# A change to a kernel

A Trainium2 kernel in Tile for eight cores. Each change is traced through the code before it is run; then its result is given, and at the end why.

## The inputs

From the reference program:

~~~python
kernel_name = 'mk_seq_preln_d2_jaxref_r8_714adf'
~~~

The reference program's inputs, by name, type and shape, before any split over the cores:

~~~text
L0_attn_x: bfloat16 [8, 512, 128]
L0_attn_w_in: bfloat16 [128, 128]
L0_attn_log_lambda: bfloat16 [128]
L0_attn_w_out: bfloat16 [128, 128]
L0_attn_D_skip: bfloat16 [128]
L0_attn_ln1_g: bfloat16 [128]
L0_attn_ln1_b: bfloat16 [128]
L0_attn_ln2_g: bfloat16 [128]
L0_attn_ln2_b: bfloat16 [128]
L0_attn_w1: bfloat16 [256, 128]
L0_attn_b1: bfloat16 [256]
L0_attn_w2: bfloat16 [128, 256]
L0_attn_b2: bfloat16 [128]
L0_ffn_router_w: bfloat16 [8, 128]
L0_ffn_w1: bfloat16 [8, 256, 128]
L0_ffn_w2: bfloat16 [8, 128, 256]
L1_attn_Wq: bfloat16 [128, 128]
L1_attn_Wk: bfloat16 [128, 128]
L1_attn_Wv: bfloat16 [128, 128]
L1_attn_Wo: bfloat16 [128, 128]
L1_ffn_gate_w: bfloat16 [128, 8]
L1_ffn_bias: bfloat16 [8]
L1_ffn_up_w: bfloat16 [8, 128, 512]
L1_ffn_up_b: bfloat16 [8, 512]
L1_ffn_down_w: bfloat16 [8, 512, 128]
L1_ffn_down_b: bfloat16 [8, 128]
L1_ffn_sw_up: bfloat16 [128, 512]
L1_ffn_sb_up: bfloat16 [512]
L1_ffn_sw_down: bfloat16 [512, 128]
L1_ffn_sb_down: bfloat16 [128]
~~~

## The kernel

This version passes the check below. Parts that the changes do not touch are left out, as marked.

~~~python
import concourse.bass as bass
from concourse import mybir
from concourse.replica_groups import get_cc_xor_peer_info
F32 = mybir.dt.float32
BF = mybir.dt.bfloat16
AF = mybir.ActivationFunctionType
OP = mybir.AluOpType
AX = mybir.AxisListType
PSUM = bass.MemoryType.PSUM
EPS = 1e-5
LNEXP = "natural_log_exp_and_others"
GELU = "gelu_and_others"
def input_shard_spec():
    return {"L0_attn_x": (("core_a", "core_b", "hbm"), None, None)}
def kernel(tc, ins, outs):
    body(tc, ins, outs)
def body(tc, ins, outs):
    nc = tc.nc
    out = outs[0]
    ENG = mybir.EngineType
    md = tc.manual_schedule(engines={ENG.Activation, ENG.SP, ENG.PE, ENG.DVE})
    md.__enter__()
    mc = tc.manual_schedule(engines={ENG.Pool})
    mc.__enter__()
    T = 512
    NT = 4
    with (
        tc.tile_pool(name="const", bufs=1) as cp,
        tc.tile_pool(name="act", bufs=1) as ap,
        tc.tile_pool(name="work", bufs=2) as wp,
    ):
        x_nat = cp.tile([128, NT, 128], BF, name="x_nat")
        wa = cp.tile([128, 6, 128], BF, name="wa")
        fw1T = cp.tile([128, 1, 2048], BF, name="fw1T")
        fw2T = cp.tile([128, 2, 1024], BF, name="fw2T")
        upw = cp.tile([128, 9, 512], BF, name="upw")
        dww = cp.tile([128, 9, 4, 128], BF, name="dww")
# ... lines 38 to 42 left out
        wq4 = cp.tile([128, 4, 128], BF, name="wq4")
# ... lines 44 to 48 left out
        ubc = cp.tile([128, 9, 512], BF, name="ubc")
        nc.sync.dma_start(ubc[:, 8, :], ins["L1_ffn_sw_up"][:][0:1, :].to_broadcast([128, 512]))
        nc.sync.dma_start(ubc[:, 0:8, :], ins["L1_ffn_up_w"][:][:, 0:1, :].rearrange("e h i -> h e i").to_broadcast([128, 8, 512]))
        nc.sync.dma_start(dww[:, 8, :, :], ins["L1_ffn_sw_down"][:].rearrange("(c p) h -> p c h", p=128))
        nc.sync.dma_start(upw[:, 0:8, :], ins["L1_ffn_up_w"][:].rearrange("e h i -> h e i"))
        nc.sync.dma_start(dww[:, 0:8, :, :].rearrange("p e c h -> p (e c) h"), ins["L1_ffn_down_w"][:].rearrange("e (c p) h -> p (e c) h", p=128))
        vca = cp.tile([128, 4], BF, name="vca")
        vcb = cp.tile([128, 4], BF, name="vcb")
        def col(eng, tl, i, nme, w=1):
            eng.dma_start(tl[:, i:i + w], ins[nme][:].rearrange("(w d) -> d w", w=w), allow_slow_non_contiguous=True)
        col(nc.scalar, vca, 0, "L0_attn_ln1_g")
        col(nc.scalar, vca, 1, "L0_attn_ln1_b")
        nc.scalar.preload_act_table_set(LNEXP)
        eps1 = cp.tile([128, 1], F32, name="eps1")
        nc.vector.memset(eps1[:], EPS)
        eps2 = cp.tile([128, 1], F32, name="eps2")
        nc.vector.memset(eps2[:], EPS * EPS / (1 + EPS))
        wz = cp.tile([128, 128], BF, name="wz")
        nc.vector.memset(wz[:], 0.0)
        ident = cp.tile([128, 128], BF, name="ident")
        nc.gpsimd.memset(ident[:], 0.0)
        nc.gpsimd.affine_select(ident[:], ident[:], [[-1, 128]], OP.not_equal, 1.0, base=0, channel_multiplier=1)
        col(nc.gpsimd, vca, 2, "L0_attn_log_lambda")
        col(nc.gpsimd, vca, 3, "L0_attn_D_skip")
        col(nc.gpsimd, vcb, 0, "L0_attn_ln2_g")
        col(nc.gpsimd, vcb, 1, "L0_attn_ln2_b")
        lmn = cp.tile([128, 2], F32, name="lmn")
        nc.gpsimd.tensor_scalar(lmn[:, 0:1], vca[:, 2:3], 0.0, None, OP.min)
        nc.gpsimd.tensor_scalar(lmn[:, 1:2], vca[:, 2:3], -1.0, 0.0, OP.mult, OP.min)
        col(nc.gpsimd, vcb, 2, "L0_attn_b1", 2)
        b2r = cp.tile([1, 128], BF, name="b2r")
        nc.gpsimd.dma_start(b2r[:], ins["L0_attn_b2"][:].rearrange("(o d) -> o d", o=1))
        ones = cp.tile([1, 128], BF, name="ones")
        nc.vector.memset(ones[:], 1.0)
        vrow = cp.tile([8, 128], BF, name="vrow")
        nc.gpsimd.dma_start(vrow[:], ins["L0_ffn_router_w"][:])
        gw = cp.tile([128, 8], BF, name="gw")
        nc.gpsimd.dma_start(gw[:], ins["L1_ffn_gate_w"][:])
        gwb = cp.tile([128, 8], BF, name="gwb")
        nc.gpsimd.dma_start(gwb[:], ins["L1_ffn_gate_w"][:][0:1, :].to_broadcast([128, 8]))
        gbias = cp.tile([1, 8], BF, name="gbias")
        nc.gpsimd.dma_start(gbias[:], ins["L1_ffn_bias"][:].rearrange("(o d) -> o d", o=1))
        dbias = cp.tile([9, 128], BF, name="dbias")
        nc.gpsimd.dma_start(dbias[0:8, :], ins["L1_ffn_down_b"][:])
        nc.gpsimd.dma_start(dbias[8:9, :], ins["L1_ffn_sb_down"][:].rearrange("(o d) -> o d", o=1))
        cmask = cp.tile([128, 128], BF, name="cmask")
        nc.gpsimd.memset(cmask[:], 0.0)
        nc.gpsimd.affine_select(cmask[:], cmask[:], [[-1, 128]], OP.is_ge, -1e30, base=0, channel_multiplier=1)
        VA = ap.tile([128, NT, 16, 9], BF, name="VA")
        nc.gpsimd.memset(VA[:], 1.0)
        gm = cp.tile([128, 4], BF, name="gm")
# ... lines 100 to 102 left out
        nhalf = cp.tile([128, 1], F32, name="nhalf")
        nc.gpsimd.memset(nhalf[:], -0.5)
        vc = cp.tile([128, 8], F32, name="vc")
        g1, b1l, lgl, Dsk, g2 = (vc[:, i:i + 1] for i in range(5))
        def stats(srcs, nme):
            n = len(srcs)
            st = wp.tile([128, n, 6], F32, name="st_" + nme)
            mv = wp.tile([128, n, 2], F32, name="mv_" + nme)
            for i, s in enumerate(srcs):
                nc.vector.bn_stats(st[:, i, :], s)
                nc.vector.bn_aggr(mv[:, i, :], st[:, i, :])
            return mv
        def rstd(mv, n, nme, eps=None):
            r = wp.tile([128, n], F32, name="r_" + nme)
            nc.scalar.activation(r[:], mv[:, :, 1], AF.Ln, bias=(eps or eps1)[:])
            nc.scalar.activation(r[:], r[:], AF.Exp, scale=-0.5)
            return r
        def norm(dst, src, mv, r, i, eng=None):
            (eng or nc.vector).tensor_scalar(dst, src, mv[:, i, 0:1], r[:, i:i + 1], OP.subtract, OP.mult)
        rwT = cp.tile([128, 8], BF, name="rwT")
        wqT = cp.tile([128, 4, 128], BF, name="wqT")
        wkm = cp.tile([128, 4, 128], BF, name="wkm")
        nc.gpsimd.memset(wkm[:], 0.0)
        z1T = ap.tile([128, T], BF, name="z1T")
        acc = ap.tile([128, NT, 128], F32, name="acc")
        waT = cp.tile([128, 6, 128], BF, name="waT")
        with tc.tile_pool(name="psA", bufs=1, space=PSUM) as pa:
            def pt(shape=None, dt=F32):
                return pa.tile(shape or [128, 512], dt, name="pa", tag="pa", bufs=4)
            wt2 = pa.tile([128, 1024], BF, name="wt2")
            wmt = pa.tile([128, 512], F32, name="wm")
            def fl(n):
                for _ in range(n):
                    nc.tensor.matmul(wmt[:, 0:128], wz[:], wz[:], start=True, stop=True, skip_group_check=True)
            H = (0, 1)
            zr = ap.tile([128, NT, 128], BF, name="zr")
            z0 = ap.tile([128, NT, 128], BF, name="z0")
            st0 = wp.tile([128, NT, 6], F32, name="st0")
            mv0 = wp.tile([128, NT, 2], F32, name="mv0")
            r2 = wp.tile([128, NT], F32, name="r2")
            r1 = wp.tile([128, NT], F32, name="r1")
            g1p = cp.tile([128, 1], F32, name="g1p")
            dgD = cp.tile([128, 128], BF, name="dgD")
            nmr = cp.tile([128, NT], F32, name="nmr")
            lsum = cp.tile([128, 1], F32, name="lsum")
            lam2 = cp.tile([128, 2], F32, name="lam2")
            woT = cp.tile([128, 128], BF, name="woT")
            w1g = cp.tile([128, 2, 128], BF, name="w1g")
            b1p = cp.tile([128, 2], F32, name="b1p")
# ... lines 152 to 155 left out
            for h in H:
                for t in (2 * h, 2 * h + 1):
                    nc.vector.bn_stats(st0[:, t, :], x_nat[:, t, :])
                for t in (2 * h, 2 * h + 1):
                    nc.vector.bn_aggr(mv0[:, t, :], st0[:, t, :])
                hs = slice(2 * h, 2 * h + 2)
                nc.scalar.activation(r2[:, hs], mv0[:, hs, 1], AF.Ln, bias=eps2[:])
                if h == 0:
# ... lines 164 to 167 left out
            nc.vector.tensor_copy(vc[:, 0:4], vca[:])
            nc.vector.tensor_scalar(g1p[:], vca[:, 0:1], float((1 + EPS) ** -0.5), None, OP.mult)
            nc.vector.tensor_add(lsum[:], lmn[:, 0:1], lmn[:, 1:2])
            zps = []
# ... lines 172 to 175 left out
            for h in H:
                zp = pt([128, 1024], BF)
                for i in range(2):
# ... lines 179 to 182 left out
                    if t == 1:
                        nc.vector.tensor_scalar(lam2[:], lmn[:], lsum[:], None, OP.mult)
                    nc.tensor.transpose(zp[:, i * 128:(i + 1) * 128], zr[:, t, :], ident[:])
                    fl(1)
                zps.append(zp)
            nc.vector.tensor_copy(waT[:, 0, :], wt1[:, 0:128])
            nc.vector.scalar_tensor_tensor(nmr[:], mv0[:, :, 0], -1.0, r1[:], OP.mult, OP.mult)
            nc.vector.tensor_scalar(woT[:], wt1[:, 128:256], lam2[:, 1:2], None, OP.mult)
            nc.vector.tensor_scalar(dgD[:], ident[:], Dsk, None, OP.mult)
            us = []
            for h in H:
                u = ap.tile([128, 256], BF, name="u%d" % h)
                nc.scalar.activation(u[:], zps[h][:, 0:256], AF.Identity, bias=b1l, scale=g1p[:])
                us.append(u)
            hps = [pa.tile([128, 4, 128], F32, name="hp", tag="hp", bufs=2) for _ in H]
            ys = []
            prev = 0.0
            for h in H:
                up = pt()
                nc.tensor.matmul(up[:, 0:256], waT[:, 0, :], us[h][:], start=True, stop=True)
                y = ap.tile([128, 256], BF, name="ys%d" % h)
                nc.vector.tensor_tensor_scan(y[:], lam2[:, 0:1].to_broadcast([128, 256]), up[:, 0:256], prev, OP.mult, OP.add)
                prev = y[:, 255:256]
                ys.append(y)
                if h == 0:
                    fl(2)
# ... lines 209 to 216 left out
            mvh = [wp.tile([128, 2, 2], F32, name="mvh%d" % h) for h in H]
            sth = [wp.tile([128, 2, 6], F32, name="sth%d" % h) for h in H]
            rh = [wp.tile([128, 2], F32, name="rh%d" % h) for h in H]
            for h in H:
                hp = hps[h]
                for i in range(2):
                    sl = slice(i * 128, (i + 1) * 128)
                    nc.tensor.matmul(hp[:, i, :], us[h][:, sl], dgD[:], start=i == 0, stop=False, skip_group_check=True)
                nc.tensor.matmul(hp[:, 0:2, :], ident[:], z0[:, 2 * h:2 * h + 2, :], start=False, stop=False, skip_group_check=True)
                if h == 0:
                    fl(2)
                for i in range(2):
                    sl = slice(i * 128, (i + 1) * 128)
                    nc.tensor.matmul(hp[:, i, :], ys[h][:, sl], woT[:], start=False, stop=True, skip_group_check=True)
                for i in range(2):
                    nc.vector.bn_stats(sth[h][:, i, :], hp[:, i, :])
# ... lines 233 to 251 left out
            for h in H:
                h2 = ap.tile([128, 2, 128], BF, name="h2%d" % h)
# ... lines 254 to 260 left out
                h2T = ap.tile([128, 256], BF, name="h2T%d" % h)
# ... lines 262 to 264 left out
            for h in H:
                hid = [ap.tile([128, 256], BF, name="hid%d%d" % (h, c)) for c in range(2)]
# ... lines 267 to 276 left out
            for h in H:
# ... lines 278 to 280 left out
                stz = wp.tile([128, 2, 6], F32, name="stz%d" % h)
                mv = wp.tile([128, 2, 2], F32, name="mvz%d" % h)
# ... lines 283 to 291 left out
            for h in H:
                z1 = ap.tile([128, 2, 128], BF, name="z1%d" % h)
# ... lines 294 to 305 left out
        def stats_mv(h, nme):
            return (wp.tile([128, 2, 6], F32, name="st_%s%d" % (nme, h)), wp.tile([128, 2, 2], F32, name="mv_%s%d" % (nme, h)))
        with tc.tile_pool(name="psB", bufs=1, space=PSUM, reuse_waits="tile") as pb:
            def p2():
                return pb.tile([128, 2, 512], F32, name="p2", tag="p2", bufs=3)
            def p1(dt=F32):
                return pb.tile([128, 512] if dt == F32 else [128, 1024], dt, name="p1", tag="p1", bufs=2)
            hps, yps = [], {}
            def b_up(e):
                hp = p2()
                for h in range(2) if e == 0 else ():
                    for c in range(2):
                        nc.tensor.matmul(hp[:, c, h * 256:(h + 1) * 256], fw1T[:, 0, c * 128:(c + 1) * 128], z1T[:, h * 256:(h + 1) * 256],
                                         start=True, stop=True)
                for c in range(2) if e else ():
                    nc.tensor.matmul(hp[:, c, :], fw1T[:, 0, e * 256 + c * 128:e * 256 + (c + 1) * 128], z1T[:], start=True, stop=True)
                hps.append(hp)
            def b_down(e):
                ha = wp.tile([128, 2, T], BF, name="ha", bufs=3)
                nc.scalar.activation(ha[:], hps[e][:], AF.Gelu)
                yp = p1()
                for t in range(NT):
                    for c in range(2):
                        nc.tensor.matmul(yp[:, t * 128:(t + 1) * 128], ha[:, c, t * 128:(t + 1) * 128],
                                         fw2T[:, c, e * 128:(e + 1) * 128], start=c == 0, stop=c == 1)
                yps[e] = yp
            def b_add(e, ts):
                for t in ts:
                    nc.vector.scalar_tensor_tensor(acc[:, t, :], yps[e][:, t * 128:(t + 1) * 128], gate[:, t, e:e + 1], acc[:, t, :], OP.mult, OP.add)
# ... lines 335 to 338 left out
            lg = ap.tile([128, NT, 8], F32, name="lg")
            nc.vector.tensor_copy(lg[:].rearrange("p a b -> p (a b)"), lgp[:, 0:32])
            b_up(1)
            mx = ap.tile([128, NT, 8], F32, name="mx")
            for t in range(NT):
                nc.vector.max(mx[:, t, :], lg[:, t, :])
            m12 = ap.tile([128, NT], F32, name="m12")
            nc.vector.tensor_add(m12[:], mx[:, :, 0], mx[:, :, 1])
            mk = ap.tile([128, NT, 8], F32, name="mk")
            nc.vector.tensor_tensor(mk[:], lg[:], mx[:, :, 1:2].to_broadcast([128, NT, 8]), OP.is_ge)
            dl = ap.tile([128, NT, 8], F32, name="dl")
            nc.vector.scalar_tensor_tensor(dl[:], m12[:].unsqueeze(2).to_broadcast([128, NT, 8]), -0.5, lg[:], OP.mult, OP.add)
            tg = ap.tile([128, NT, 8], F32, name="tg")
            gate = ap.tile([128, NT, 8], F32, name="gate")
# ... lines 353 to 363 left out
            def statc(h):
                st, mv = stats_mv(h, "c")
                for i in range(2):
                    nc.vector.bn_stats(st[:, i, :], acc[:, 2 * h + i, :])
                for i in range(2):
                    nc.vector.bn_aggr(mv[:, i, :], st[:, i, :])
                mvs.append(mv)
# ... lines 371 to 378 left out
            z2n = [ap.tile([128, 128], BF, name="z2n%d" % t) for t in range(NT)]
# ... lines 380 to 383 left out
        x3 = ap.tile([128, NT, 128], F32, name="x3")
        z3h = [ap.tile([128, 256], BF, name="z3h%d" % h) for h in range(2)]
        evd = [nc.dram_tensor("evd%d" % h, [7, 2, 128, 128], BF) for h in range(2)]
        zts = [ap.tile([128, 128], BF, name="zts%d" % t) for t in range(NT)]
        for t in range(NT):
            nc.gpsimd.memset(zts[t][:, 0:1], 1.0)
        gwd = cp.tile([128, 8], F32, name="gwd")
        gwh = cp.tile([128, 8], BF, name="gwh")
        gwl = cp.tile([128, 8], BF, name="gwl")
# ... lines 393 to 401 left out
        with tc.tile_pool(name="psM", bufs=1, space=PSUM, reuse_waits="tile") as pmm:
            def pm(dt=F32):
                return pmm.tile([128, 512] if dt == F32 else [128, 1024], dt, name="pm", tag="pm", bufs=1)
            def po():
                return pmm.tile([128, 512], F32, name="po", tag="po", bufs=1)
            psS = tc.tile_pool(name="psS", bufs=1, space=PSUM, reuse_waits="tile")
            pc = psS.__enter__()
            def psu():
                return pc.tile([128, 2, 512], F32, name="psu", tag="psu", bufs=3)
            AC, VC = nc.scalar.copy, nc.vector.tensor_copy
            z2h = [ap.tile([128, 256], BF, name="z2h%d" % h) for h in range(2)]
            QT = [ap.tile([128, 256], BF, name="QT%d" % h) for h in range(2)]
            KT = ap.tile([128, 4, T], BF, name="KT")
            def z2T(h, eng):
                zp = pm(BF)
                for i in range(2):
                    nc.tensor.transpose(zp[:, i * 128:(i + 1) * 128], z2n[2 * h + i][:], ident[:])
                eng(z2h[h][:], zp[:, 0:256])
            def q_mm(h, dst):
                nc.tensor.matmul(dst, wqT[:, 0, :], z2h[h][:], start=True, stop=True)
            def k_mm(h, a, dst):
                for i in range(2):
                    nc.tensor.matmul(dst[:, i * 256:(i + 1) * 256], wkm[:, 2 * a + i, :], z2h[h][:], start=True, stop=True)
            def v_mm(h, dst):
                for i in range(2):
                    nc.tensor.matmul(dst[:, i * 128:(i + 1) * 128], z2h[h][:, i * 128:(i + 1) * 128], wqT[:, 2, :], start=True, stop=True)
            def q_cp(h, src):
                nc.vector.tensor_scalar(QT[h][:], src, float(8 ** -0.5), None, OP.mult)
            def k_cp(h, a, src, eng):
                eng(KT[:, 2 * a:2 * a + 2, h * 256:(h + 1) * 256], src.rearrange("p (i w) -> p i w", i=2))
            def v_cp(h, src, eng):
                eng(VA[:, 2 * h:2 * h + 2, :, 0:8], src.rearrange("p (t h d) -> p t h d", t=2, h=16))
            QM = {t: ap.tile([128, 4, 128], BF, name="QM%d" % t) for t in range(NT)}
            def q_mask(t):
                nc.gpsimd.tensor_tensor(QM[t][:], QT[t // 2][:, (t % 2) * 128:(t % 2 + 1) * 128].unsqueeze(1).to_broadcast([128, 4, 128]),
                                        gm[:].unsqueeze(2).to_broadcast([128, 4, 128]), OP.mult)
# ... lines 438 to 454 left out
            rs.append(rstd(mvs[1], 2, "c1"))
            k_cp(0, 1, k1[:, 0, :], AC)
            v_cp(0, vp[:, 0:256], AC)
            for t in (2, 3):
                norm(z2n[t][:], acc[:, t, :], mvs[1], rs[1], t - 2)
            pts = {}
            sk = [0]
            hooks = {}
            tl = {}
            def units(qt):
                W = (qt + 1) * 128
                hpb = 512 // W
                nb = 4 // hpb
                nm = wp.tile([128, 16], F32, name="nm")
                nm0 = wp.tile([128, 16], F32, name="nm0", bufs=1)
                P = wp.tile([128, 16, W], BF, name="P%d" % qt, bufs=1)
                PT = wp.tile([128, 16 * (qt + 1), 128], BF, name="PT%d" % qt, bufs=1)
                pts[qt] = PT
                for b in range(nb):
                    n4 = 4 * hpb
                    for a in range(2):
                        if qt == 2:
                            for g in range(2):
                                gg = 2 * a + g
                                p = b * 4 + gg
                                sv = ps1()[:, 0:W]
                                nc.tensor.matmul(sv, QM[qt][:, gg, :], KT[:, b, 0:W], start=True, stop=False, skip_group_check=True)
                                nc.tensor.matmul(sv[:, W - 128:W], ident[:], cmask[:], start=False, stop=True, skip_group_check=True)
                                nc.vector.tensor_reduce(nm[:, p:p + 1], sv, AX.X, OP.max, negate=True)
                                nc.scalar.activation(P[:, p, :], sv, AF.Exp, bias=nm[:, p:p + 1])
                            after(qt, b, a, P, PT, n4)
                            continue
                        first = sk[0] == 0
                        if first:
                            svs = [u.rearrange("p (i w) -> p i w", w=W) for u in (s0, s1)]
                        else:
                            sv = psu()[:, :, 0:hpb * W].rearrange("p g (i w) -> p g i w", w=W)
                            svs = [sv[:, g] for g in range(2)]
                        for g in range(2):
                            gg = 2 * a + g
                            gs = slice(32 * gg, 32 * gg + 32)
                            for i in range(hpb):
                                if first:
                                    nc.tensor.matmul(svs[g][:, i, :], QT[0][gs, 128:256], KT[gs, b * hpb + i, 0:W],
                                                     start=i == 0, stop=False, skip_group_check=True, tile_position=(32 * gg, 0))
                                else:
                                    nc.tensor.matmul(svs[g][:, i, :], QM[qt][:, gg, :], KT[:, b * hpb + i, 0:W], start=i == 0, stop=False, skip_group_check=True)
                            nc.tensor.matmul(svs[g][:, :, W - 128:W], ident[:], cmask[:].unsqueeze(1).to_broadcast([128, hpb, 128]),
                                             start=False, stop=True, skip_group_check=True)
                        p0 = (b * 4 + 2 * a) * hpb
                        if not first:
                            nc.vector.tensor_reduce(nm[:, p0:p0 + 2 * hpb].rearrange("p (g i) -> p g i", g=2), sv, AX.X, OP.max, negate=True)
                        for g in range(2):
                            nmx = nm0 if first and g else nm
                            if first:
                                nc.vector.tensor_reduce(nmx[:, g * hpb:(g + 1) * hpb], svs[g], AX.X, OP.max, negate=True)
                            for i in range(hpb):
                                p = p0 + g * hpb + i
                                nc.scalar.activation(P[:, p, :], svs[g][:, i, :], AF.Exp, bias=nmx[:, p:p + 1])
                        after(qt, b, a, P, PT, n4)
            def after(qt, b, a, P, PT, n4):
                if a == 1:
                    nc.sync.dma_start_transpose(PT[:, b * n4 * (qt + 1):(b + 1) * n4 * (qt + 1), :],
                                                P[:, b * n4:(b + 1) * n4, :].rearrange("p h w -> p (h w)"))
                for hk in hooks.get(sk[0], []):
                    hk()
                sk[0] += 1
            def warm(tile_, n):
                for _ in range(n):
                    nc.tensor.matmul(tile_[:], ident[:], KT[:, 0, :], start=True, stop=True, skip_group_check=True)
            def tPV(qt, b, dst=None):
                hpb = 512 // ((qt + 1) * 128)
                PT = pts[qt]
                if b == 0:
                    tl["o", qt] = dst or po()
                o = tl["o", qt]
                for g in range(4):
                    for i in range(hpb):
                        p = (b * 4 + g) * hpb + i
                        h = 4 * g + b * hpb + i
                        for kt in range(qt + 1):
                            nc.tensor.matmul(o[:, h * 9:h * 9 + 9], PT[:, p * (qt + 1) + kt, :], VA[:, kt, h, :],
                                             start=b == 0 and g == 0 and i == 0 and kt == 0, stop=kt == qt, skip_group_check=True)
            def tN(qt):
                ov = tl["o", qt][:, 0:144].rearrange("p (h d) -> p h d", h=16)
                rc = wp.tile([128, 16], F32, name="rc")
                nc.vector.reciprocal(rc[:], ov[:, :, 8])
                on = wp.tile([128, 16, 8], BF, name="on")
                nc.vector.tensor_mul(on[:], ov[:, :, 0:8], rc[:].unsqueeze(2).to_broadcast([128, 16, 8]))
                tl["on", qt] = on
            def tT(qt, eng=None):
                op_ = pm(BF)
                nc.tensor.transpose(op_[:, 0:128], tl["on", qt][:].rearrange("p h d -> p (h d)"), ident[:])
                oT = wp.tile([128, 128], BF, name="oT")
                (eng or VC)(oT[:], op_[:, 0:128])
                tl["oT", qt] = oT
            def tX(qt, act=False, split=False):
                wo = pm()
                nc.tensor.matmul(wo[:, 0:128], tl["oT", qt][:], wqT[:, 3, :], start=True, stop=True)
                nc.vector.tensor_add(x3[:, qt, :], acc[:, qt, :], wo[:, 0:128])
                mv = stats([x3[:, qt, :]], "t")
                zt = zts[qt]
                if act:
                    r = rstd(mv, 1, "t")
                    tl["n", qt] = lambda: norm(zt[:, 1:128], x3[:, qt, 1:128], mv, r, 0)
                    return
                r = wp.tile([128, 1], F32, name="r_t2")
                nc.gpsimd.tensor_scalar(r[:], mv[:, 0, 1:2], EPS, None, OP.add)
                nc.gpsimd.tensor_tensor(r[:], r[:], nhalf[:], OP.pow)
                tl["n", qt] = lambda: norm(zt[:, 1:128], x3[:, qt, 1:128], mv, r, 0, None if split else nc.gpsimd)
                if not split:
                    tl["n", qt]()
            TL = [[1, 3], [0, 2]]
            WHERE = {t: (h, i) for h in range(2) for i, t in enumerate(TL[h])}
            def tZ(qt):
                h, i = WHERE[qt]
                zq = pm(BF)
                nc.tensor.transpose(zq[:, 0:128], zts[qt][:], ident[:])
                nc.vector.tensor_copy(z3h[h][:, i * 128:(i + 1) * 128], zq[:, 0:128])
            h1 = {}
            def h1b():
                h1["qv"], h1["k"] = po(), pm()
                q_mm(1, h1["qv"][:, 0:256])
                k_mm(1, 0, h1["k"][:])
                q_cp(1, h1["qv"][:, 0:256])
                q_mask(3)
                q_mask(0)
                q_mask(2)
                k_cp(1, 0, h1["k"][:], AC)
            def h1c():
                k = pm()
                k_mm(1, 1, k[:])
                k_cp(1, 1, k[:], VC)
            def h1d():
                v_mm(1, h1["qv"][:, 256:512])
                v_cp(1, h1["qv"][:, 256:512], VC)
            hooks.update({
                0: [lambda: z2T(1, VC)],
                1: [h1b],
                3: [h1c],
                4: [h1d],
                8: [lambda: tPV(1, 0)],
                9: [lambda: tPV(1, 1)],
                12: [lambda: tN(1)],
                13: [lambda: tT(1), lambda: tPV(3, 0), lambda: tPV(3, 1)],
                14: [lambda: tX(1), lambda: tPV(3, 2)],
                15: [lambda: tPV(3, 3)],
                16: [lambda: tN(3), lambda: tZ(1)],
                17: [lambda: tT(3, AC)],
                19: [lambda: tX(3, True)],
                20: [lambda: tl["n", 3](), lambda: warm(pm(), 4)],
                21: [lambda: tZ(3), lambda: tPV(2, 0), lambda: warm(pm(), 4)],
            })
            for qt in (1, 3, 0):
                units(qt)
            psS.__exit__(None, None, None)
            psS = tc.tile_pool(name="psT", bufs=1, space=PSUM, reuse_waits="tile")
            pc1 = psS.__enter__()
            def ps1():
                return pc1.tile([128, 512], F32, name="ps1", tag="ps1", bufs=6)
            units(2)
            nc.scalar.preload_act_table_set(GELU)
            psS.__exit__(None, None, None)
            psD = tc.tile_pool(name="psD", bufs=1, space=PSUM, reuse_waits="tile")
            pd = psD.__enter__()
            def d2():
                return pd.tile([128, 2, 512], F32, name="d2", tag="d2", bufs=2)
            def d1():
                return pd.tile([128, 512], F32, name="d1", tag="d1", bufs=2)
            mines = [ap.tile([128, 128], BF, name="mine%d" % t) for t in range(NT)]
            ORDERS = [[0, 1, 2, 8, 3, 4, 5, 6, 7], [0, 1, 2, 3, 4, 5, 6, 7, 8]]
            st = [{}, {}]
            def router(h):
                z3 = z3h[h]
                w9 = wp.tile([128, 2, 9], BF, name="w9")
                nc.gpsimd.memset(w9[:], 1.0)
                lgp = pm()
                for t in range(2):
                    nc.tensor.matmul(lgp[:, t * 8:t * 8 + 8], z3[:, t * 128:(t + 1) * 128], gwh[:], start=True, stop=False)
                    nc.tensor.matmul(lgp[:, t * 8:t * 8 + 8], z3[:, t * 128:(t + 1) * 128], gwl[:], start=False, stop=True)
                sc = wp.tile([128, 2, 8], F32, name="sc")
                nc.scalar.activation(sc[:].rearrange("p a b -> p (a b)"), lgp[:, 0:16], AF.Tanh, scale=0.5)
                yield
                nc.vector.tensor_scalar(sc[:], sc[:], 0.5, 0.5, OP.mult, OP.add)
                yield
                mx2 = wp.tile([128, 2, 8], F32, name="mx2")
                for t in range(2):
                    nc.vector.max(mx2[:, t, :], sc[:, t, :])
                yield
                den = wp.tile([128, 2, 1], F32, name="den")
                nc.vector.scalar_tensor_tensor(den[:], mx2[:, :, 0:1], 1e-6, mx2[:, :, 1:2], OP.add, OP.add)
                yield
                nc.vector.reciprocal(den[:], den[:])
                yield
                scd = wp.tile([128, 2, 8], F32, name="scd")
                nc.vector.tensor_mul(scd[:], sc[:], den[:].to_broadcast([128, 2, 8]))
                yield
                w2g = wp.tile([128, 2, 8], F32, name="w2g")
                for t in range(2):
                    nc.vector.scalar_tensor_tensor(w2g[:, t, :], sc[:, t, :], mx2[:, t, 1:2], scd[:, t, :], OP.is_ge, OP.mult)
                st[h]["w2g"] = w2g
                st[h]["acc2"] = wp.tile([128, 2, 128], F32, name="acc2")
                yield
                nc.vector.tensor_copy(w9[:, :, 0:8], w2g[:])
                st[h]["w9"] = w9
            def routerT(h):
                wtb = pm(BF)
                for t in range(2):
                    nc.tensor.transpose(wtb[0:9, t * 128:(t + 1) * 128], st[h]["w9"][:, t, :], ident[:])
                wT = wp.tile([9, 256], BF, name="wT")
                st[h]["wT"] = wT
                nc.vector.tensor_copy(wT[:], wtb[0:9, 0:256])
            gens = []
            def step(n=1):
                for _ in range(n):
                    if gens:
                        try:
                            next(gens[0])
                        except StopIteration:
                            gens.pop(0)
            def d_up(h, e):
                ha = wp.tile([128, 4, 256], BF, name="hb2", bufs=4)
                hp = d2()
                for c in range(4):
                    nc.tensor.matmul(hp[:, c // 2, (c % 2) * 256:(c % 2 + 1) * 256], upw[:, e, c * 128:(c + 1) * 128], z3h[h][:], start=True, stop=True)
                nc.scalar.activation(ha[:].rearrange("p (a c) t -> p a (c t)", a=2), hp[:], AF.Gelu)
                st[h][e] = ha
            def d_down(h, e):
                ha, acc2, w2g = st[h][e], st[h]["acc2"], st[h]["w2g"]
                yp = d1()
                for t in range(2):
                    ysl = yp[:, t * 128:(t + 1) * 128]
                    if e == 8:
                        nc.tensor.matmul(ysl, st[h]["wT"][:, t * 128:(t + 1) * 128], dbias[:], start=True, stop=False)
                    for c in range(4):
                        nc.tensor.matmul(ysl, ha[:, c, t * 128:(t + 1) * 128], dww[:, e, c, :], start=c == 0 and e != 8, stop=c == 3)
                for t in range(2):
                    ysl = yp[:, t * 128:(t + 1) * 128]
                    if e == 8:
                        if t == 0:
                            nc.vector.tensor_add(acc2[:].rearrange("p a b -> p (a b)"), acc2[:].rearrange("p a b -> p (a b)"), yp[:, 0:256])
                    elif e == 0:
                        nc.vector.tensor_scalar(acc2[:, t, :], ysl, w2g[:, t, e:e + 1], None, OP.mult)
                    else:
                        nc.vector.scalar_tensor_tensor(acc2[:, t, :], ysl, w2g[:, t, e:e + 1], acc2[:, t, :], OP.mult, OP.add)
                    step()
            def d_fin(h):
                acc2 = st[h]["acc2"]
                am = wp.tile([128, 2], F32, name="am")
                nc.vector.tensor_reduce(am[:], acc2[:], AX.X, OP.max, apply_absolute_value=True)
                yield
                nc.vector.tensor_scalar(am[:], am[:], 1e-5, None, OP.add)
                yield
                nc.vector.reciprocal(am[:], am[:])
                yield
                for t in range(2):
                    nc.vector.scalar_tensor_tensor(mines[TL[h][t]][:], acc2[:, t, :], am[:, t:t + 1], x3[:, TL[h][t], :], OP.mult, OP.add)
            ITEMS = [(h, e) for h in range(2) for e in ORDERS[h]]
            def dense(hooks):
                n = len(ITEMS)
                for k in range(n + 2):
                    if k < n:
                        d_up(*ITEMS[k])
                    for hk in hooks.get(k, []):
                        hk()
                    if k >= 2:
                        d_down(*ITEMS[k - 2])
                        if k - 2 == n // 2 - 1:
                            gens.append(d_fin(0))
                gens.append(d_fin(1))
                step(20)
            def start(h):
                gens.append(router(h))
                step()
            dense({0: [lambda: tPV(0, 0, d1()), lambda: tN(0), lambda: start(0), lambda: step(10), lambda: warm(d1(), 1)],
                   1: [lambda: tT(0), lambda: tPV(2, 1), lambda: warm(d1(), 2)],
                   2: [lambda: tX(0), lambda: tPV(2, 2)],
                   4: [lambda: routerT(0), lambda: tPV(2, 3), lambda: tN(2)],
                   5: [lambda: tT(2)],
                   6: [lambda: tZ(0), lambda: tX(2, split=True)],
                   7: [lambda: tl["n", 2]()],
                   8: [lambda: tZ(2)],
                   9: [lambda: start(1)],
                   10: [lambda: step(2)],
                   14: [lambda: routerT(1)]})
            psD.__exit__(None, None, None)
        def store(h):
            t0 = TL[h][0]
            dst = out[1:8, :, :].rearrange("r (a b p) d -> r a b (p d)", a=2, b=2)
            dst = dst[:, :, 1] if h == 0 else dst[:, :, 0]
            nc.sync.dma_start(dst, evd[h][:].rearrange("r i p d -> r i (p d)"))
        def own(t):
            nc.sync.dma_start(out[0, t * 128:(t + 1) * 128, :], mines[t][:])
        GO = TL[0] + TL[1]
        with tc.collective(replica_groups=[list(range(8))], shared_outs=[e[:] for e in evd], sems=2) as cc:
            for arm in tc.SwitchCoreId([ENG.Pool, ENG.SP], n=128):
                me = arm.logical % 8
                if me == 0:
# ... lines 753 to 762 left out
                    store(1)
                else:
                    info = get_cc_xor_peer_info(arm.logical, me, node_id_4=arm.node_id_4)
                    for t in GO:
                        h, i = WHERE[t]
                        cc.remote_dma(evd[h][me - 1, i], mines[t][:], remote_sem=cc.sems[h], pid=info.peer_pid,
                                      routing_id=info.peer_routing_id, dma_engine_mask=info.peer_dma_mask)
        mc.__exit__(None, None, None)
        md.__exit__(None, None, None)
~~~

## The check

Each version is built for the chip and then run in the instruction-level simulator with its race detector on. The run must end, and the outputs must be finite and agree with the reference within bounds. A version can fail by a data race, a semaphore race, a deadlock, NaN or inf, wrong values, a read of memory that it has not written, or a refusal by the build. The simulator fills memory that was never written with NaN and refuses most reads of bytes that still belong to an earlier tile. Tile gives a tile its slot at its first write; tiles of one tag take their slots in the order in which the code first writes them, while other ready work may be reordered; a deadlock over slots is found when the kernel is built.

## Change 1, to the kernel above

~~~diff
--- before.py
+++ after.py
@@ -3,6 +3,8 @@
 from concourse.replica_groups import get_cc_xor_peer_info
 F32 = mybir.dt.float32
 BF = mybir.dt.bfloat16
+I32 = mybir.dt.int32
+U32 = mybir.dt.uint32
 AF = mybir.ActivationFunctionType
 OP = mybir.AluOpType
 AX = mybir.AxisListType
@@ -63,6 +65,9 @@
         nc.vector.memset(eps1[:], EPS)
         eps2 = cp.tile([128, 1], F32, name="eps2")
         nc.vector.memset(eps2[:], EPS * EPS / (1 + EPS))
+        pri = cp.tile([1, 8], F32, name="pri")
+        for e in range(8):
+            nc.vector.memset(pri[:, e:e + 1], e / 16)
         wz = cp.tile([128, 128], BF, name="wz")
         nc.vector.memset(wz[:], 0.0)
         ident = cp.tile([128, 128], BF, name="ident")
@@ -622,25 +627,50 @@
             def d1():
                 return pd.tile([128, 512], F32, name="d1", tag="d1", bufs=2)
             mines = [ap.tile([128, 128], BF, name="mine%d" % t) for t in range(NT)]
-            ORDERS = [[0, 1, 2, 8, 3, 4, 5, 6, 7], [0, 1, 2, 3, 4, 5, 6, 7, 8]]
+            SH = 8
             st = [{}, {}]
-            def router(h):
+            def route_mm(h):
                 z3 = z3h[h]
-                w9 = wp.tile([128, 2, 9], BF, name="w9")
-                nc.gpsimd.memset(w9[:], 1.0)
                 lgp = pm()
                 for t in range(2):
                     nc.tensor.matmul(lgp[:, t * 8:t * 8 + 8], z3[:, t * 128:(t + 1) * 128], gwh[:], start=True, stop=False)
                     nc.tensor.matmul(lgp[:, t * 8:t * 8 + 8], z3[:, t * 128:(t + 1) * 128], gwl[:], start=False, stop=True)
                 sc = wp.tile([128, 2, 8], F32, name="sc")
                 nc.scalar.activation(sc[:].rearrange("p a b -> p (a b)"), lgp[:, 0:16], AF.Tanh, scale=0.5)
-                yield
+                w9 = wp.tile([128, 2, 9], BF, name="w9")
+                nc.gpsimd.memset(w9[:, :, 8:9], 1.0)
+                st[h].update(sc=sc, w9=w9)
+            def route_mask(h):
+                sc = st[h]["sc"]
                 nc.vector.tensor_scalar(sc[:], sc[:], 0.5, 0.5, OP.mult, OP.add)
                 yield
                 mx2 = wp.tile([128, 2, 8], F32, name="mx2")
                 for t in range(2):
                     nc.vector.max(mx2[:, t, :], sc[:, t, :])
                 yield
+                mk2 = wp.tile([128, 2, 8], BF, name="mk2")
+                nc.vector.tensor_tensor(mk2[:], sc[:], mx2[:, :, 1:2].to_broadcast([128, 2, 8]), OP.is_ge)
+                st[h].update(mx2=mx2, mk2=mk2)
+                yield
+            def key_mm(h):
+                kp = pm()
+                for t in range(2):
+                    nc.tensor.matmul(kp[0:1, 0:8], st[h]["w9"][:, 0, 8:9], st[h]["mk2"][:, t, :], start=t == 0, stop=t == 1)
+                st[h]["kp"] = kp
+            def route_idx(h):
+                key = wp.tile([1, 8], F32, name="key")
+                nc.vector.scalar_tensor_tensor(key[:], st[h]["kp"][0:1, 0:8], 0.0, pri[:], OP.is_gt, OP.add)
+                yield
+                srt = wp.tile([1, 8], F32, name="srt")
+                nc.vector.max(srt[:], key[:])
+                yield
+                idx = wp.tile([1, 16], U32, name="idx")
+                nc.vector.max_index(idx[:, 0:8], srt[:], key[:])
+                nc.vector.tensor_scalar(idx[:, 8:16].bitcast(I32), srt[:], 1.0, None, OP.is_lt)
+                st[h]["idx"] = idx
+                yield
+            def route_w(h):
+                sc, mx2, w9 = st[h]["sc"], st[h]["mx2"], st[h]["w9"]
                 den = wp.tile([128, 2, 1], F32, name="den")
                 nc.vector.scalar_tensor_tensor(den[:], mx2[:, :, 0:1], 1e-6, mx2[:, :, 1:2], OP.add, OP.add)
                 yield
@@ -650,13 +680,12 @@
                 nc.vector.tensor_mul(scd[:], sc[:], den[:].to_broadcast([128, 2, 8]))
                 yield
                 w2g = wp.tile([128, 2, 8], F32, name="w2g")
-                for t in range(2):
-                    nc.vector.scalar_tensor_tensor(w2g[:, t, :], sc[:, t, :], mx2[:, t, 1:2], scd[:, t, :], OP.is_ge, OP.mult)
+                nc.vector.tensor_mul(w2g[:], scd[:], st[h]["mk2"][:])
+                yield
+                nc.vector.tensor_copy(w9[:, :, 0:8], w2g[:])
                 st[h]["w2g"] = w2g
                 st[h]["acc2"] = wp.tile([128, 2, 128], F32, name="acc2")
                 yield
-                nc.vector.tensor_copy(w9[:, :, 0:8], w2g[:])
-                st[h]["w9"] = w9
             def routerT(h):
                 wtb = pm(BF)
                 for t in range(2):
@@ -667,37 +696,62 @@
             gens = []
             def step(n=1):
                 for _ in range(n):
-                    if gens:
+                    while gens:
                         try:
                             next(gens[0])
+                            break
                         except StopIteration:
                             gens.pop(0)
-            def d_up(h, e):
+            def slots(h, eng, lo, hi):
+                _, v = nc.values_load_multi_w_load_instructions(
+                    st[h]["idx"][0:1, lo:hi].bitcast(I32), engines=[eng], min_val=0, max_val=7,
+                    skip_runtime_bounds_check_because="indices of the maxima of eight entries")
+                for k in range(lo, hi):
+                    st[h][eng, k] = v[k - lo]
+            def d_up(h, k):
                 ha = wp.tile([128, 4, 256], BF, name="hb2", bufs=4)
                 hp = d2()
+                e = slice(SH, SH + 1) if k == SH else bass.ds(st[h][ENG.PE, k], 1)
                 for c in range(4):
                     nc.tensor.matmul(hp[:, c // 2, (c % 2) * 256:(c % 2 + 1) * 256], upw[:, e, c * 128:(c + 1) * 128], z3h[h][:], start=True, stop=True)
                 nc.scalar.activation(ha[:].rearrange("p (a c) t -> p a (c t)", a=2), hp[:], AF.Gelu)
-                st[h][e] = ha
-            def d_down(h, e):
-                ha, acc2, w2g = st[h][e], st[h]["acc2"], st[h]["w2g"]
+                st[h]["ha", k] = ha
+            def d_down(h, k, nstep=1):
+                ha, acc2, w2g = st[h]["ha", k], st[h]["acc2"], st[h]["w2g"]
                 yp = d1()
+                e = slice(SH, SH + 1) if k == SH else bass.ds(st[h][ENG.PE, k], 1)
+                if k == SH:
+                    for t in range(2):
+                        nc.tensor.matmul(yp[:, t * 128:(t + 1) * 128], st[h]["wT"][:, t * 128:(t + 1) * 128], dbias[:],
+                                         start=t == 0, stop=False, skip_group_check=True)
                 for t in range(2):
-                    ysl = yp[:, t * 128:(t + 1) * 128]
-                    if e == 8:
-                        nc.tensor.matmul(ysl, st[h]["wT"][:, t * 128:(t + 1) * 128], dbias[:], start=True, stop=False)
                     for c in range(4):
-                        nc.tensor.matmul(ysl, ha[:, c, t * 128:(t + 1) * 128], dww[:, e, c, :], start=c == 0 and e != 8, stop=c == 3)
+                        nc.tensor.matmul(yp[:, t * 128:(t + 1) * 128], ha[:, c, t * 128:(t + 1) * 128], dww[:, e, c, :],
+                                         start=c == 0 and t == 0 and k != SH, stop=c == 3, skip_group_check=True)
+                if k == SH:
+                    nc.vector.tensor_copy(acc2[:].rearrange("p a b -> p (a b)"), yp[:, 0:256])
+                    step(nstep)
+                    return
                 for t in range(2):
-                    ysl = yp[:, t * 128:(t + 1) * 128]
-                    if e == 8:
-                        if t == 0:
-                            nc.vector.tensor_add(acc2[:].rearrange("p a b -> p (a b)"), acc2[:].rearrange("p a b -> p (a b)"), yp[:, 0:256])
-                    elif e == 0:
-                        nc.vector.tensor_scalar(acc2[:, t, :], ysl, w2g[:, t, e:e + 1], None, OP.mult)
-                    else:
-                        nc.vector.scalar_tensor_tensor(acc2[:, t, :], ysl, w2g[:, t, e:e + 1], acc2[:, t, :], OP.mult, OP.add)
-                    step()
+                    nc.vector.scalar_tensor_tensor(acc2[:, t, :], yp[:, t * 128:(t + 1) * 128], w2g[:, t, bass.ds(st[h][ENG.DVE, k], 1)],
+                                                   acc2[:, t, :], OP.mult, OP.add)
+                    step(nstep)
+            def d_extra(h):
+                def flag(k):
+                    return nc.values_load(st[h]["idx"][0:1, 8 + k:9 + k].bitcast(I32), min_val=0, max_val=1,
+                                          skip_runtime_bounds_check_because="result of a comparison")
+                def pair(k):
+                    slots(h, ENG.PE, k, k + 2)
+                    slots(h, ENG.DVE, k, k + 2)
+                    for i in range(2):
+                        d_up(h, k + i)
+                    for i in range(2):
+                        d_down(h, k + i, 0)
+                f4, f6 = flag(4), flag(6)
+                with tc.If(f4 == 0, preferred_fallthrough_block=False):
+                    pair(4)
+                    with tc.If(f6 == 0, preferred_fallthrough_block=False):
+                        pair(6)
             def d_fin(h):
                 acc2 = st[h]["acc2"]
                 am = wp.tile([128, 2], F32, name="am")
@@ -709,34 +763,66 @@
                 yield
                 for t in range(2):
                     nc.vector.scalar_tensor_tensor(mines[TL[h][t]][:], acc2[:, t, :], am[:, t:t + 1], x3[:, TL[h][t], :], OP.mult, OP.add)
-            ITEMS = [(h, e) for h in range(2) for e in ORDERS[h]]
-            def dense(hooks):
-                n = len(ITEMS)
-                for k in range(n + 2):
-                    if k < n:
-                        d_up(*ITEMS[k])
-                    for hk in hooks.get(k, []):
-                        hk()
-                    if k >= 2:
-                        d_down(*ITEMS[k - 2])
-                        if k - 2 == n // 2 - 1:
-                            gens.append(d_fin(0))
-                gens.append(d_fin(1))
-                step(20)
-            def start(h):
-                gens.append(router(h))
-                step()
-            dense({0: [lambda: tPV(0, 0, d1()), lambda: tN(0), lambda: start(0), lambda: step(10), lambda: warm(d1(), 1)],
-                   1: [lambda: tT(0), lambda: tPV(2, 1), lambda: warm(d1(), 2)],
-                   2: [lambda: tX(0), lambda: tPV(2, 2)],
-                   4: [lambda: routerT(0), lambda: tPV(2, 3), lambda: tN(2)],
-                   5: [lambda: tT(2)],
-                   6: [lambda: tZ(0), lambda: tX(2, split=True)],
-                   7: [lambda: tl["n", 2]()],
-                   8: [lambda: tZ(2)],
-                   9: [lambda: start(1)],
-                   10: [lambda: step(2)],
-                   14: [lambda: routerT(1)]})
+                    yield
+            route_mm(0)
+            d_up(0, SH)
+            tPV(0, 0, d1())
+            tN(0)
+            gens.append(route_mask(0))
+            step(3)
+            tT(0)
+            key_mm(0)
+            tPV(2, 1)
+            gens.append(route_idx(0))
+            step(3)
+            tX(0)
+            tPV(2, 2)
+            gens.append(route_w(0))
+            step(5)
+            tPV(2, 3)
+            tN(2)
+            routerT(0)
+            tT(2, AC)
+            d_down(0, SH)
+            tX(2, split=True)
+            slots(0, ENG.PE, 0, 4)
+            d_up(0, 0)
+            d_up(0, 1)
+            tZ(0)
+            slots(0, ENG.DVE, 0, 4)
+            d_down(0, 0)
+            tl["n", 2]()
+            d_up(0, 2)
+            tZ(2)
+            d_down(0, 1)
+            route_mm(1)
+            d_up(0, 3)
+            gens.append(route_mask(1))
+            d_down(0, 2, 2)
+            d_up(1, SH)
+            key_mm(1)
+            gens.append(route_idx(1))
+            gens.append(route_w(1))
+            d_down(0, 3, 4)
+            d_extra(0)
+            step(9)
+            routerT(1)
+            slots(1, ENG.PE, 0, 4)
+            slots(1, ENG.DVE, 0, 4)
+            gens.append(d_fin(0))
+            d_up(1, 0)
+            d_down(1, SH)
+            d_up(1, 1)
+            d_down(1, 0)
+            d_up(1, 2)
+            d_down(1, 1)
+            d_up(1, 3)
+            d_down(1, 2)
+            d_down(1, 3)
+            step(9)
+            d_extra(1)
+            gens.append(d_fin(1))
+            step(9)
             psD.__exit__(None, None, None)
         def store(h):
             t0 = TL[h][0]
~~~

### Trace

1. Hunks in order.
- I32 and U32 are named.
- `pri` [1,8] F32 in `cp` gets eight one-element memsets.
- `router` is split into `route_mm`, `route_mask`, `key_mm`, `route_idx` and `route_w`. New `wp` tiles are `mk2`, `key`, `srt`, `idx`; one new user `kp` joins tag `pm` (one buffer).
- `w9` now gets only column 8 from Pool. `w2g` is a product with `mk2`.
- `step` loops past exhausted generators.
- `slots` loads registers; `d_up` and `d_down` index by register; `d_down` has one start per bank.
- `d_extra` adds two nested `tc.If`.
- `dense` becomes a straight list. The `warm` calls on `d1` go, and `tT(2)` uses ACT.

2. Who writes the key's operands? `nc.gpsimd.memset(w9[:, :, 8:9], 1.0)` writes both t columns, and `key_mm` reads `w9[:, 0, 8:9]`, [128,1] BF. `mk2` [128,2,8] is written whole by `is_ge`. Output `kp[0:1, 0:8]` has M=1, N=8; t=0 starts and t=1 accumulates. The counts are sums over 256 tokens, at least 0. GpSimd writes only SBUF here, and the PSUM operand is read by DVE alone. These are legal.

3. Is the sort right? `key = (kp > 0) + e/16`: active keys run from 1.0 to 1.4375, inactive from 0 to 0.4375, all distinct. `max` yields eight in falling order, and `max_index` finds each once, so `idx[0:8]` is a permutation of 0..7. `idx[8:16] = srt < 1.0` is 0 exactly for an active slot; expert 0 active has key exactly 1.0, which is not below 1.0. All 16 words are written before `st[h]["idx"] = idx`. The bounds 0..7 and 0..1 hold.

4. Do generators deliver names before their readers? Half 0: `step(3)` runs the scale, max and `mk2`; `key_mm(0)` follows. With `route_idx(0)` appended, `step(3)` first pops the finished mask generator, then does key, srt, idx. `route_w` with `step(5)`: den, reciprocal, scd, w2g, then the `w9` copy with `st["w2g"]` and `st["acc2"]` before the fifth yield. `routerT(0)` and `d_down(0, SH)` come later.
Half 1: `d_down(0, 2, 2)` makes four calls: scale, max, `mk2`, pop. `key_mm(1)` follows. `d_down(0, 3, 4)` makes eight: key, srt, idx, den (after a pop), reciprocal, scd, w2g, `w9` copy. That is exactly enough, and `routerT(1)` comes after.
`d_fin(0)` advances once in `d_down(1, SH)`, twice in `d_down(1, 0)`, and stores `mines` in `d_down(1, 1)`. By then `d_extra(0)` has ended. `d_fin(1)` has `step(9)` for five yields. Every name exists in time.

5. Does the transpose of `w9` read unwritten bytes? Columns 0..7 come from `tensor_copy(w9[:, :, 0:8], w2g[:])`, column 8 from Pool. All nine are written.

6. Can the single `pm` buffer lock? The order is lgp(0), op(0), kp(0), wo(0), wtb(0), op(2), wo(2), zq(0), zq(2), lgp(1), kp(1), wtb(1). Each reader is issued before the next owner's matmul: Tanh, the oT copy, key, the x3 add, the wT copy, the ACT copy, and so on. For half 1, `key` sits in `d_down(0, 3, 4)`, and no `pm` is asked for between it and `key_mm(1)`. On DVE, the oT copy of `tT(0)` follows `route_mask`, which waits only for Tanh; PE's `tT(0)` waits for `tN(0)`, earlier on DVE. No cycle.

7. PSUM bits in `d_down`: `yp` is one bank. For an ordinary slot, t=0,c=0 has start and clears the bank's bits; columns 0:128 accumulate over c=1..3. t=1,c=0 has no start and finds columns 128:256 clear, so it overwrites; c=1..3 add. For SH, the t=0 bias starts, the t=1 bias overwrites clear columns, then all eight matmuls add. The Trainium skill's PSUM page states this idiom: first flag only on the first matmul, later groups on disjoint columns. Correct.

8. Is `acc2` initialised first? `d_down(h, SH)` copies 256 columns. In half 0 it precedes `d_down(0, 0)`; in half 1 it precedes `d_down(1, 0)`. The bias sum is included through `wT`. Yes.

9. Do omitted experts lose weight? Slots 0..3 always run; an inactive one has gate 0 for every token. If slot 4 is active, 4 and 5 run; if slot 6 is active, 6 and 7 run. A slot 5 active without slot 4 is impossible by the order. Slot 7 is likewise covered. `mk2` is the same comparison that masks `scd`, so an expert left out has zero gates. Values agree.

10. `hb2` with four buffers: first writes go (0,SH), (0,0), (0,1), (0,2), (0,3), (1,SH), then (0,4), (0,5), (0,6), (0,7) inside the Ifs. (1,SH) stays live across `d_extra(0)`, its reader being later. Would a fixed rotation give (0,7) the slot of (1,SH)? Counting tenth against sixth, yes, and that would be a cycle. But slots come from a pool of free ones at first write: at (0,6) and (0,7) only (1,SH) and the new tiles are live, since (0,4) and (0,5) have been read by `d_down` in the same pair. Three live of four. It closes by free-slot allocation.

11. `d2` has two buffers, four banks; `d1` two, `pm` one, `po` one: eight banks. In `pair`, two `d_up` take both `d2` buffers, each freed by its Gelu. `d1`: tPV(0) takes one, freed by `tN(0)`, and the yps alternate after it. Nothing is held across.

12. Dynamic operands: `upw[:, ds, ...]` is [128,1,128] stationary, `dww[:, ds, c, :]` [128,1,128] moving, and `w2g[:, t, ds]` a [128,1] pointer scalar. Partition dim 0 is untouched and sizes match 128 columns and 128 outputs. The registers belong to PE for matmuls and DVE for the scalar, loaded on those engines; the loads follow `idx`. Extra slots are loaded inside the If that uses them. `f6` is loaded before both Ifs and used inside the first. All engines evaluate the branch from one value. The Trainium skill does not say more on register offsets for these; nothing printed contradicts them.

13. Inputs of half 1: `tZ(0)` follows `tX(0)`; `tl["n", 2]()` precedes `tZ(2)`; `route_mm(1)` and `d_up(1, SH)` follow both. `z3h[1]` is complete.

14. Space grows by a few hundred bytes per partition.

15. Weighing: the riskiest new access is the slot of (0,7) in `hb2` while (1,SH) is live; step 10 closes it by free-slot allocation at first write. Next is register-indexed operands inside nested Ifs, where the names and bounds close. No printed line leads to a failure, so the forecast is a pass, with residual doubt over the conditional blocks.

Verdict before the run: it passes the check (chance of passing: 73 in 100).

### Result

The version deadlocked.

~~~text
concourse.bass_interp.DeadlockException: Deadlock detected!
Tile hb2_1578 (needed by I-1567, BassTileConditionalBlock from kernel.py::751) is waiting for a slot of tag 'hb2' (without tag= or offset=, a tile's tag is its name) of pool 'work' (bufs=4); only 1 of that tag's slots is held (by hb2_1516), but this control-flow block can't start until as many are free as its body uses.
If the tiles on a line above must be live at the same time, raise bufs= for their tag or give some of them another tag.
Core 0, ins I-1662, InstMatmult from kernel.py::692 deadlocked waiting for instruction I-1567, BassTileConditionalBlock from kernel.py::751 to start in instruction I-1662
Core 0, ins I-1663, InstMatmult from kernel.py::692 deadlocked waiting for instruction I-1662, InstMatmult from kernel.py::692 to start in instruction I-1663
Core 0, ins I-1665, InstTensorCopy from kernel.py::695 deadlocked waiting for instruction I-1662, InstMatmult from kernel.py::692 to complete in instruction I-1665
Core 0, ins I-1665, InstTensorCopy from kernel.py::695 deadlocked waiting for instruction I-1663, InstMatmult from kernel.py::692 to complete in instruction I-1665
Core 0, ins I-1665, InstTensorCopy from kernel.py::695 deadlocked waiting for instruction I-1567, BassTileConditionalBlock from kernel.py::751 to start in instruction I-1665
Core 0, ins I-1670, InstTensorLoad from kernel.py::706 deadlocked waiting for instruction I-1663, InstMatmult from kernel.py::692 to start in instruction I-1670
Core 0, ins I-1679, InstTensorLoad from kernel.py::706 deadlocked waiting for instruction I-1665, InstTensorCopy from kernel.py::695 to start in instruction I-1679
Core 0, ins I-1686, InstMatmult from kernel.py::716 deadlocked waiting for instruction I-1634, InstMatmult from kernel.py::716 to start in instruction I-1686
Core 0, ins I-1686, InstMatmult from kernel.py::716 deadlocked waiting for instruction I-1670, InstTensorLoad from kernel.py::706 to start in instruction I-1686
[cut]
~~~

## Trying a fix

The message says that the block from line 751, the outer `tc.If(f4 == 0, ...)`, cannot start: it wants as many free `hb2` slots as its body uses, while `hb2_1516` holds one of four. The body calls `pair(4)` and, nested, `pair(6)`: four `d_up`, so four `hb2` tiles. `d_up(1, SH)` stands before `d_extra(0)`, and its tile is read only by `d_down(1, SH)`, after `routerT(1)` and behind the block on PE; I-1662 waits for I-1567. Three slots are free, four are needed, and the release lies behind the block. The change's `d_extra` with this order sets it off. One repair is to leave four `hb2` slots free there. A tag of its own for the shared expert's tile keeps the order and suits both `d_extra` calls. The rest of the message is cut.

~~~diff
--- before.py
+++ after.py
@@ -710,5 +710,5 @@
                     st[h][eng, k] = v[k - lo]
             def d_up(h, k):
-                ha = wp.tile([128, 4, 256], BF, name="hb2", bufs=4)
+                ha = wp.tile([128, 4, 256], BF, name="hbs" if k == SH else "hb2", bufs=1 if k == SH else 4)
                 hp = d2()
                 e = slice(SH, SH + 1) if k == SH else bass.ds(st[h][ENG.PE, k], 1)
~~~

Before each block all earlier `hb2` tiles have been read by their `d_down`, so four slots are free. `hbs` needs one buffer: `d_down(0, SH)` reads the first tile before `d_up(1, SH)` writes the second. The cost is 2 KiB per partition, which the printed tiles seem to leave room for. The body also makes four `d2` and four `d1` tiles with two buffers each; none is held outside, but that count, or a fault in the register operands, may show next. Chance of passing: 73 in 100.

The patched version passed the check.

The pass confirms that the block starts once no `hb2` tile is held across it, and that the `d2` and `d1` tiles and the register operands pass as they stand; the patched version was not run on a chip. The patch cures the fault and keeps the order. It gives up 2 KiB per partition, which fits. Moving `d_up(1, SH)` behind `d_extra(0)` is another place to mend, untested.

## Why change 1 failed

The rule that decides the case comes from the message: a control-flow block whose body first writes all its tiles of a tag starts only when as many slots of that tag are free as the body uses, up to `bufs` at most. The tiles are counted over the whole body before it starts, not one by one as earlier ones are released, and a nested If counts with the outer body: `pair(4)` alone uses two `hb2` tiles, and three slots were free.

The kernel before the change had the same four buffers but no conditional around `d_up`: each call took one slot, and the `d_down` two items later released it.

On a chip. The build stops while the instructions are being ordered, so no program exists and nothing reaches a chip.

The trace in hindsight. Step 10 went wrong. It named the right tag, listed (1,SH) as live across `d_extra(0)`, and then closed with "Three live of four. It closes by free-slot allocation." It counted the tiles inside the If one by one, with (0,4) and (0,5) released before (0,6), where the block's start counts them all together. The printed order of `d_up(1, SH)`, `d_extra(0)`, `d_down(1, SH)`, with the `d_up` calls under `tc.If(f4 == 0, ...)` counted together, shows the shortage.

Step 11 treated the block's `d2` and `d1` tiles in the same one-by-one way. Its conclusion that they do not lock stands, since the patched version leaves both tags alone and passes. The body makes four tiles of each on two buffers, so a block does not need more slots than the tag has. Step 15 ranked the right place as riskiest but relied on step 10. The generator counts for the routing in step 4 recount correctly.

To carry over. When unrolled work moves into a Tile conditional, count each tag's tiles in the whole body, nested Ifs included and up to `bufs` at most, and compare with `bufs` less the tiles written before the block, not used in it and still read after it.
